# A change to a kernel

A Trainium2 kernel in Tile for eight cores. Each change is traced through the code before it is run; then its result is given, and at the end why.

## The inputs

From the reference program:

~~~python
kernel_name = 'mk_xattn_ffn_d1_seqx_r4_265d83'
~~~

The reference program's inputs, by name, type and shape, before any split over the cores:

~~~text
x: bfloat16 [16, 128, 256]
ctx_1024: bfloat16 [16, 128, 256]
L0_xattn_igate_kernel: bfloat16 [768, 8]
L0_xattn_igate_bias: bfloat16 [8]
L0_xattn_fgate_kernel: bfloat16 [768, 8]
L0_xattn_fgate_bias: bfloat16 [8]
L0_ffn_switch_w: bfloat16 [256, 8]
L0_ffn_switch_b: bfloat16 [8]
L0_ffn_w1: bfloat16 [8, 256, 1024]
L0_ffn_b1: bfloat16 [8, 1024]
L0_ffn_w2: bfloat16 [8, 1024, 256]
L0_ffn_b2: bfloat16 [8, 256]
~~~

## The kernel

This version passes the check below.

~~~python
import math
from concourse import mybir
from concourse.libnrt import CoreAddress, get_dma_mask_from_physical, logical_to_physical_core_id
A = mybir.AluOpType
AF = mybir.ActivationFunctionType
AX = mybir.AxisListType
F32 = mybir.dt.float32
BF = mybir.dt.bfloat16
U32 = mybir.dt.uint32
I16 = mybir.dt.int16
I32 = mybir.dt.int32
EN = mybir.EngineType
NEG = -1.0e30
def input_shard_spec():
    m = ("core_a", "core_b", "hbm")
    return {"x": (m, None, None), "ctx_1024": (m, None, None)}
def kernel(tc, ins, outs):
    nc = tc.nc
    with (
        tc.sbuf_pool(name="const", bufs=1) as cp,
        tc.sbuf_pool(name="work", bufs=2) as wp,
        tc.psum_pool(name="psT", bufs=2) as ppT,
        tc.psum_pool(name="psL", bufs=4) as ppL,
        tc.psum_pool(name="psQ", bufs=2) as ppQ,
        tc.manual_schedule(engines={EN.PE, EN.Activation, EN.DVE, EN.Pool, EN.SP}),
    ):
        body(tc, nc, ins, outs[0], cp, wp, {"T": ppT, "L": ppL, "Q": ppQ})
def body(tc, nc, ins, out, cp, wp, pools):
    V, S_, G_, P_ = nc.vector, nc.scalar, nc.gpsimd, nc.tensor
    cnt = [0]
    def sb(shape, dt, name):
        return cp.tile(shape, dt, name=name)
    def wk(shape, dt, name, b):
        return wp.tile(shape, dt, name=f"{name}{b}", tag=name)
    def ps(shape, dt, tag):
        cnt[0] += 1
        return pools[tag].tile(shape, dt, tag=tag, name=f"ps{cnt[0]}")
    S_.preload_act_table_set("natural_log_exp_and_others")
    xt = sb([128, 2, 256], BF, "xt")
    ct = sb([128, 2, 256], BF, "ct")
    wg = sb([128, 2, 6, 32], BF, "wg")
    gbr = sb([2, 2, 32], BF, "gbr")
    swb = sb([128, 2, 8], BF, "swb")
    sbb = sb([1, 8], BF, "sbb")
    b1r = sb([64, 128], BF, "b1r")
    b2t = sb([8, 256], BF, "b2t")
    w1t = sb([128, 8, 2, 1024], BF, "w1t")
    w2t = sb([128, 8, 8, 256], BF, "w2t")
    def load(o, i):
        nc.sync.dma_start(out=o, in_=i)
    def load_w1(e):
        load(w1t[:, e], ins["L0_ffn_w1"][e].rearrange("(k p) f -> p k f", p=128))
    def load_w2(e, f0=0, f1=8):
        load(w2t[:, e, f0:f1], ins["L0_ffn_w2"][e].rearrange("(k p) d -> p k d", p=128)[:, f0:f1])
    ones = sb([128, 128], BF, "ones")
    zb = sb([128, 256], BF, "zb")
    onesf = sb([128, 128], F32, "onesf")
    eps5 = sb([128, 1], F32, "eps5")
    kz = sb([128, 4, 2, 2, 128], BF, "kz")
    vext = sb([128, 2, 8, 41], BF, "vext")
    every = [sb([128, 8, 256], BF, f"every{b}") for b in range(2)]
    V.memset(ones[:], 1.0)
    V.memset(zb[:], 0.0)
    NM = sb([128, 128], BF, "NM")
    V.memset(NM[64:128, :], 0.0)
    V.memset(wg[:], 0.0)
    V.memset(gbr[:], 0.0)
    V.memset(onesf[:], 1.0)
    V.memset(eps5[:], 1e-5)
    V.memset(vext[:, :, :, 32:33], 1.0)
    V.memset(kz[:].bitcast(U32), 0)
    load(xt[:], ins["x"].rearrange("b p d -> p b d"))
    load(ct[:], ins["ctx_1024"].rearrange("b p d -> p b d"))
    load(wg[:, 0, :, 0:8], ins["L0_xattn_igate_kernel"].rearrange("(k p) h -> p k h", p=128))
    load(wg[:, 1, :, 0:8], ins["L0_xattn_fgate_kernel"].rearrange("(k p) h -> p k h", p=128))
    load_w1(0)
    for g, nm in enumerate(("L0_xattn_igate_bias", "L0_xattn_fgate_bias")):
        load(gbr[g : g + 1, :, 0:8], ins[nm].rearrange("(o h) -> o h", o=1).unsqueeze(1).to_broadcast([1, 2, 8]))
    load(swb[:], ins["L0_ffn_switch_w"].rearrange("(k p) e -> p k e", p=128))
    load_w2(0)
    load(sbb[:], ins["L0_ffn_switch_b"].rearrange("(o e) -> o e", o=1))
    load_w1(1)
    load(b1r[:], ins["L0_ffn_b1"].rearrange("e (k f) -> (e k) f", f=128))
    load(b2t[:], ins["L0_ffn_b2"][:, :])
    load_w2(1)
    for e in range(2, 6):
        load_w1(e)
        load_w2(e)
    load_w1(6)
    load_w1(7)
    load_w2(6)
    for f in (0, 2, 4, 6):
        load_w2(7, f, f + 2)
    ident = sb([128, 128], BF, "ident")
    G_.affine_select(out=ident[:], in_=ones[:], pattern=[[-1, 128]], compare_op=A.is_equal, fill=0.0, base=0, channel_multiplier=1)
    maskneg = sb([128, 128], BF, "maskneg")
    G_.affine_select(out=maskneg[:], in_=zb[:, 0:128], pattern=[[1, 128]], compare_op=A.is_ge, fill=NEG, base=0, channel_multiplier=-1)
    gsel = sb([2, 2, 128], BF, "gsel")
    G_.affine_select(out=gsel[:], in_=ones[0:2, :].unsqueeze(1).to_broadcast([2, 2, 128]), pattern=[[-1, 2], [0, 128]], compare_op=A.is_equal, fill=0.0, base=0, channel_multiplier=1)
    hmask = sb([128, 4], BF, "hmask")
    G_.affine_select(out=hmask[:], in_=ones[:, 0:4], pattern=[[-32, 4]], compare_op=A.is_ge, fill=0.0, base=0, channel_multiplier=1)
    G_.affine_select(out=hmask[:], in_=hmask[:], pattern=[[32, 4]], compare_op=A.is_ge, fill=0.0, base=31, channel_multiplier=-1)
    ident_f = sb([128, 128], F32, "ident_f")
    G_.affine_select(out=ident_f[:], in_=onesf[:], pattern=[[-1, 128]], compare_op=A.is_equal, fill=0.0, base=0, channel_multiplier=1)
    tri = sb([128, 128], BF, "tri")
    G_.affine_select(out=tri[:], in_=ones[:], pattern=[[1, 128]], compare_op=A.is_ge, fill=0.0, base=0, channel_multiplier=-1)
    iota = sb([128, 512], I16, "iota")
    iota8 = sb([128, 8], F32, "iota8")
    sel2 = sb([128, 64], BF, "sel2")
    xn = sb([128, 2, 256], BF, "xn")
    st = sb([128, 2, 6], F32, "st")
    mv = sb([128, 2, 2], F32, "mv")
    rs1 = sb([128, 2], F32, "rs1")
    xT = sb([128, 2, 2, 128], BF, "xT")
    kT = sb([128, 2, 2, 128], BF, "kT")
    qT = sb([128, 2, 2, 128], BF, "qT")
    px = ps([128, 2, 2, 128], F32, "T")
    pk = ps([128, 2, 2, 128], BF, "T")
    gp = ps([64, 2, 128], F32, "L")
    pl = [ps([128, 4, 128], F32, "L") for _ in range(3)]
    mneg4 = maskneg[:].unsqueeze(1).to_broadcast([128, 4, 128])
    def warm(n, t):
        for _ in range(n):
            P_.matmul(t, lhsT=zb[:, 0:128], rhs=zb[:], start=True, stop=True)
    def prefill(i):
        P_.matmul(pl[i][:], lhsT=ident[:], rhs=mneg4, start=True, stop=False)
    warm(8, pl[0][:, 0:2, :])
    for b in range(2):
        for k in range(2):
            P_.matmul(px[:, b, k, :], lhsT=xt[:, b, k * 128 : (k + 1) * 128], rhs=ident[:], start=True, stop=True)
    for b in range(2):
        for k in range(2):
            P_.transpose(pk[:, b, k, :], ct[:, b, k * 128 : (k + 1) * 128], ident[:])
    warm(2, pl[0][:, 0:2, :])
    P_.matmul(gp[:], lhsT=zb[0:1, 0:64], rhs=zb[0:1, :], start=True, stop=False)
    for b in range(2):
        V.bn_stats(st[:, b, :], xt[:, b, :])
    for b in range(2):
        V.bn_aggr(mv[:, b, :], st[:, b, :])
    S_.activation(rs1[:], mv[:, :, 1], AF.Ln, bias=eps5[:])
    S_.activation(rs1[:], rs1[:], AF.Exp, scale=-0.5)
    S_.copy(xT[:], px[:])
    V.tensor_copy(kT[:], pk[:])
    for b in range(2):
        V.tensor_scalar(out=xn[:, b, :], in0=xt[:, b, :], scalar1=mv[:, b, 0:1], scalar2=rs1[:, b : b + 1], op0=A.subtract, op1=A.mult)
    V.tensor_copy(kz[96:128, 3], kT[96:128])
    G_.tensor_copy(kz[0:32, 0], kT[0:32])
    G_.tensor_copy(kz[32:64, 1], kT[32:64])
    S_.copy(kz[64:96, 2], kT[64:96])
    pq = [ps([128, 2, 128], BF, "T") for _ in range(2)]
    def gate(g, kb, src, last=False):
        for b in range(2):
            P_.matmul(gp[32 * b : 32 * b + 32, g, :], lhsT=wg[:, g, kb, :], rhs=src[:, b, kb % 2, :], start=False, stop=last)
    for kb in (2, 4):
        for g in (1, 0):
            gate(g, kb, kT)
    for b in range(2):
        for k in range(2):
            P_.transpose(pq[b][:, k, :], xn[:, b, k * 128 : (k + 1) * 128], ident[:])
    V.tensor_copy(qT[:, 0], pq[0][:])
    S_.copy(qT[:, 1], pq[1][:])
    for kb in (3, 5):
        for g in (1, 0):
            gate(g, kb, kT)
    P_.matmul(gp[:], lhsT=gbr[:].rearrange("p a b -> p (a b)"), rhs=gsel[:].rearrange("p a b -> p (a b)"), start=False, stop=False)
    for g in (1, 0):
        for kb in (0, 1):
            gate(g, kb, qT, last=(g == 0 and kb == 1))
    V.tensor_tensor(sel2[:], ident[:, 0:64], ident[:, 64:128], op=A.add)
    az = sb([64, 128], F32, "az")
    mz = sb([64, 128], F32, "mz")
    S_.activation(az[:], gp[:, 1, :], AF.Abs)
    S_.activation(az[:], az[:], AF.Exp, scale=-1.0)
    S_.activation(az[:], az[:], AF.Ln, bias=1.0)
    V.tensor_scalar(out=mz[:], in0=gp[:, 1, :], scalar1=0.0, scalar2=None, op0=A.min)
    wbd = sb([128, 2, 4, 8], BF, "wbd")
    for k in range(2):
        G_.tensor_tensor(wbd[:, k], swb[:, k, :].unsqueeze(1).to_broadcast([128, 4, 8]), hmask[:].unsqueeze(2).to_broadcast([128, 4, 8]), op=A.mult)
    for b in range(2):
        G_.tensor_copy(vext[:, b, :, 0:32], ct[:, b, :].rearrange("p (h d) -> p h d", d=32))
    qks = sb([128, 4, 4, 128], BF, "qks")
    pqk = []
    def qk(b, half):
        t = ps([128, 4, 128], F32, "Q")
        pqk.append(t)
        for h in range(4):
            P_.matmul(t[:, h, :], lhsT=kz[:, h, b, half, :], rhs=qT[:, b, half, :], start=True, stop=True)
    def qkev(i):
        S_.activation(qks[:, i], pqk[i][:], AF.Copy, scale=1.0 / math.sqrt(32.0))
    qk(0, 0)
    qk(0, 1)
    prefill(0)
    prefill(1)
    prefill(2)
    pv = ps([128, 5, 32], F32, "T")
    for b in range(2):
        for k in range(2):
            P_.matmul(pv[:, 2 * b + k, :], lhsT=kT[:, b, k, :], rhs=wbd[:, k].rearrange("p a b -> p (a b)"), start=True, stop=True)
    pw = pv[:, 4, :].rearrange("p (a e) -> p a e", e=8)
    for b in range(2):
        for k in range(2):
            P_.matmul(pw[:, b, :], lhsT=xT[:, b, k, :], rhs=swb[:, k, :], start=(k == 0), stop=(k == 1))
    for k in range(2):
        P_.matmul(pw[:, 2, :], lhsT=ones[:], rhs=swb[:, k, :], start=(k == 0), stop=(k == 1))
    P_.matmul(pw[:, 3, :], lhsT=ones[0:1, :], rhs=sbb[:], start=True, stop=True)
    xw = sb([128, 4, 8], F32, "xw")
    qkev(0)
    qkev(1)
    qk(1, 0)
    qk(1, 1)
    cs = sb([64, 128], F32, "cs")
    g = sb([64, 128], F32, "g")
    M = sb([64, 128], F32, "M")
    Gt = sb([128, 128], BF, "Gt")
    cm = sb([64, 128], F32, "cm")
    V.tensor_tensor_scan(cs[:], mz[:], az[:], 0.0, op0=A.add, op1=A.subtract)
    V.tensor_tensor(g[:], gp[:, 0, :], cs[:], op=A.subtract)
    S_.copy(Gt[0:64, :], g[:])
    qkev(2)
    qkev(3)
    V.tensor_tensor_scan(M[:], g[:], g[:], -3.0e38, op0=A.max, op1=A.max)
    V.tensor_scalar(out=NM[0:64, :], in0=M[:], scalar1=-1.0, scalar2=None, op0=A.mult)
    V.tensor_tensor(Gt[64:128, :], g[:], Gt[0:64, :], op=A.subtract)
    V.tensor_tensor(cm[:], NM[0:64, :], cs[:], op=A.subtract)
    V.tensor_copy(vext[:, :, :, 33:41], pv[:, 0:4, :].rearrange("p (b k) (h e) -> p b (k h) e", b=2, e=8))
    V.tensor_copy(xw[:], pw)
    CT = [wk([128, 8, 128], BF, "CT", b) for b in range(2)]
    E = sb([128, 64], F32, "E")
    D = {}
    def logd(b, half):
        t = pl[2 * b + half]
        h0 = 32 * b + 4 * half
        for h in range(4):
            P_.matmul(t[:, h, :], lhsT=ident[:, h0 + h : h0 + h + 1].to_broadcast([128, 128]), rhs=NM[:], start=False, stop=False)
        P_.matmul(t[:], lhsT=Gt[:], rhs=sel2[:, h0 : h0 + 4].unsqueeze(2).to_broadcast([128, 4, 128]), start=False, stop=True)
    def expd(b, half):
        D[b, half] = wk([128, 4, 128], BF, "D", f"{b}{half}")
        S_.activation(D[b, half][:], pl[2 * b + half][:], AF.Exp)
    def cmul(b, half):
        V.tensor_tensor(CT[b][:, 4 * half : 4 * half + 4, :], qks[:, 2 * b + half], D[b, half][:], op=A.mult)
    pn = [None, None]
    def num(b):
        pn[b] = ps([128, 8, 41], F32, "T")
        for h in range(8):
            P_.matmul(pn[b][:, h, :], lhsT=CT[b][:, h, :], rhs=vext[:, b, h, :], start=True, stop=True)
    G_.iota(iota[:], pattern=[[1024, 8], [1, 64]], base=1, channel_multiplier=0)
    G_.iota(iota8[:], pattern=[[1, 8]], base=0, channel_multiplier=0, allow_small_or_imprecise_dtypes=True)
    for b in range(2):
        G_.memset(every[b][:].bitcast(U32), 0)
    x1 = sb([128, 2, 256], BF, "x1")
    xn2 = sb([128, 2, 256], BF, "xn2")
    sq, ss, n1, vv, hn, mv2, st2, rs2, nb2, tp, tr = ({} for _ in range(11))
    lg, m8, i8, nm, ix, p1, pc = ({} for _ in range(7))
    oh = sb([128, 2, 8], BF, "oh")
    S = sb([128, 2, 512], BF, "S")
    es = sb([128, 2], F32, "es")
    prob = sb([128, 2], F32, "prob")
    phl = sb([128, 2, 2], BF, "phl")
    ohp = sb([128, 2, 8], BF, "ohp")
    pslot = sb([128, 4], F32, "pslot")
    def norm_1(b):
        n1[b] = wk([128, 8], F32, "n1", b)
        V.scalar_tensor_tensor(out=n1[b][:], in0=pn[b][:, :, 32], scalar=1e-6, in1=E[:, 32 * b : 32 * b + 8], op0=A.subtract, op1=A.max, reverse0=True)
    def norm_2(b):
        V.scalar_tensor_tensor(out=n1[b][:], in0=pn[b][:, :, 32], scalar=1e-6, in1=n1[b][:], op0=A.add, op1=A.max)
    def norm_3(b):
        V.scalar_tensor_tensor(out=n1[b][:], in0=n1[b][:], scalar=1e-6, in1=n1[b][:], op0=A.mult, op1=A.mult)
    def square(b):
        sq[b] = wk([128, 8, 32], F32, "sq", b)
        S_.activation(sq[b][:], pn[b][:, :, 0:32], AF.Square)
    def norm_4(b):
        ss[b] = wk([128, 8], F32, "ss", b)
        V.tensor_reduce(ss[b][:], sq[b][:], axis=AX.X, op=A.add)
    def norm_5(b):
        vv[b] = wk([128, 8], F32, "vv", b)
        V.scalar_tensor_tensor(out=vv[b][:], in0=ss[b][:], scalar=1.0 / 32.0, in1=n1[b][:], op0=A.mult, op1=A.add)
        S_.activation(vv[b][:], vv[b][:], AF.Ln)
        S_.activation(vv[b][:], vv[b][:], AF.Exp, scale=-0.5)
    def res_a(b):
        hn[b] = wk([128, 8, 32], BF, "hn", b)
        V.tensor_tensor(hn[b][:], pn[b][:, :, 0:32], vv[b][:].unsqueeze(2).to_broadcast([128, 8, 32]), op=A.mult)
    def res_b(b, eng):
        eng.tensor_tensor(x1[:, b, :], hn[b][:].rearrange("p h d -> p (h d)"), xt[:, b, :], op=A.add)
    def stat_1(b):
        st2[b] = wk([128, 6], F32, "st2", b)
        V.bn_stats(st2[b][:], x1[:, b, :])
    def stat_2(b):
        mv2[b] = wk([128, 2], F32, "mv2", b)
        V.bn_aggr(mv2[b][:], st2[b][:])
        rs2[b] = wk([128, 1], F32, "rs2", b)
        S_.activation(rs2[b][:], mv2[b][:, 1:2], AF.Ln, bias=eps5[:])
        S_.activation(rs2[b][:], rs2[b][:], AF.Exp, scale=-0.5)
    def rout_1(b):
        tp[b] = wk([128, 8, 8], F32, "tp", b)
        V.tensor_tensor(tp[b][:], pn[b][:, :, 33:41], vv[b][:].unsqueeze(2).to_broadcast([128, 8, 8]), op=A.mult)
    def rout_2(b):
        tr[b] = wk([128, 8], F32, "tr", b)
        V.tensor_reduce(tr[b][:], tp[b][:].rearrange("p h e -> p e h"), axis=AX.X, op=A.add)
    def rout_3(b):
        V.tensor_tensor(tr[b][:], tr[b][:], xw[:, b, :], op=A.add)
    def rout_4(b):
        V.scalar_tensor_tensor(out=tr[b][:], in0=xw[:, 2, :], scalar=mv2[b][:, 0:1], in1=tr[b][:], op0=A.mult, op1=A.subtract, reverse1=True)
    def rout_5(b):
        lg[b] = wk([128, 8], F32, "lg", b)
        V.scalar_tensor_tensor(out=lg[b][:], in0=tr[b][:], scalar=rs2[b][:], in1=xw[:, 3, :], op0=A.mult, op1=A.add)
    def rout_6(b):
        m8[b] = wk([128, 8], F32, "m8", b)
        V.max(m8[b][:], lg[b][:])
    def rout_7(b):
        i8[b] = wk([128, 8], U32, "i8", b)
        V.max_index(i8[b][:], m8[b][:], lg[b][:])
    def rout_8(b):
        V.tensor_scalar(out=oh[:, b, :], in0=iota8[:], scalar1=i8[b][:, 0:1], scalar2=None, op0=A.is_equal)
    def pool_a(b):
        nm[b] = wk([128, 1], F32, "nm", b)
        G_.tensor_scalar(out=nm[b][:], in0=m8[b][:, 0:1], scalar1=-1.0, scalar2=0.0, op0=A.mult, op1=A.add)
    def slot_0(b):
        ix[b] = wk([128, 1], F32, "ix", b)
        V.tensor_scalar(out=ix[b][:], in0=i8[b][:, 0:1], scalar1=1024.0, scalar2=None, op0=A.mult)
    def pexp(b):
        ex = wk([128, 8], F32, "ex", b)
        S_.activation(ex[:], lg[b][:], AF.Exp, bias=nm[b][:], accum_out=es[:, b : b + 1])
    def nbias(b):
        nb2[b] = wk([128, 1], F32, "nb2", b)
        V.tensor_scalar(out=nb2[b][:], in0=mv2[b][:, 0:1], scalar1=rs2[b][:], scalar2=-1.0, op0=A.mult, op1=A.mult)
    def xnorm(b):
        S_.activation(xn2[:, b, :], x1[:, b, :], AF.Identity, bias=nb2[b][:], scale=rs2[b][:])
    def rank(b):
        pc[b] = ps([128, 8], F32, "L")
        for j in range(b):
            P_.matmul(pc[b][:], lhsT=ones[:], rhs=oh[:, j, :], start=(j == 0), stop=False)
        P_.matmul(pc[b][:], lhsT=tri[:], rhs=oh[:, b, :], start=(b == 0), stop=True)
    def slot_1(b):
        p1[b] = wk([128, 1], F32, "p1", b)
        jk = wk([128, 8], F32, "jk", b)
        V.scalar_tensor_tensor(out=jk[:], in0=pc[b][:], scalar=1.0, in1=oh[:, b, :], op0=A.mult, op1=A.mult, accum_out=p1[b][:])
    def slot_2(b):
        V.tensor_scalar(out=S[:, b, :], in0=iota[:], scalar1=ix[b][:], scalar2=p1[b][:], op0=A.subtract, op1=A.is_equal)
    pl.append(ps([128, 4, 128], F32, "L"))
    warm(3, pl[3][:, 0:2, :])
    prefill(3)
    logd(0, 0)
    expd(0, 0)
    logd(0, 1)
    expd(0, 1)
    cmul(0, 0)
    pe = ps([128, 64], F32, "T")
    P_.transpose(pe[:], cm[:], ident_f[0:64, 0:64])
    S_.activation(E[:], pe[:], AF.Exp)
    logd(1, 0)
    expd(1, 0)
    logd(1, 1)
    cmul(0, 1)
    num(0)
    expd(1, 1)
    cmul(1, 0)
    V.tensor_scalar(out=E[:], in0=E[:], scalar1=1e18, scalar2=1e-6, op0=A.min, op1=A.add)
    cmul(1, 1)
    num(1)
    dm = ps([128, 4, 128], F32, "L")
    warm(48, dm[:, 0:2, :])
    square(0)
    square(1)
    norm_1(0)
    norm_4(0)
    norm_2(0)
    norm_1(1)
    norm_3(0)
    norm_2(1)
    norm_5(0)
    norm_4(1)
    norm_3(1)
    res_a(0)
    norm_5(1)
    res_b(0, G_)
    rout_1(0)
    rout_2(0)
    res_a(1)
    rout_3(0)
    rout_1(1)
    res_b(1, V)
    stat_1(0)
    rout_2(1)
    stat_2(0)
    stat_1(1)
    stat_2(1)
    rout_3(1)
    rout_4(0)
    rout_5(0)
    nbias(0)
    xnorm(0)
    rout_6(0)
    rout_4(1)
    rout_5(1)
    nbias(1)
    xnorm(1)
    rout_6(1)
    rout_7(0)
    pool_a(0)
    pexp(0)
    rout_7(1)
    rout_8(0)
    rank(0)
    rout_8(1)
    rank(1)
    most = ps([128, 8], F32, "L")
    for b in range(2):
        P_.matmul(most[:], lhsT=ones[:], rhs=oh[:, b, :], start=(b == 0), stop=(b == 1))
    warm(5, dm[:, 0:2, :])
    slot_0(0)
    slot_0(1)
    slot_1(0)
    slot_1(1)
    pool_a(1)
    pexp(1)
    slot_2(0)
    slot_2(1)
    S_.preload_act_table(AF.Gelu_apprx_tanh)
    pb = ps([128, 64], BF, "T")
    P_.transpose(pb[:], b1r[:], ident[0:64, 0:64])
    b1t = sb([128, 64], F32, "b1t")
    xs = sb([128, 2, 8, 64], BF, "xs")
    pd = [ps([128, 8, 64], F32, "Q") for _ in range(2)]
    for c in range(2):
        for k in range(2):
            for b in range(2):
                P_.matmul(pd[k][:, 4 * c : 4 * c + 4], lhsT=xn2[:, b, k * 128 : (k + 1) * 128], rhs=S[:, b, 256 * c : 256 * c + 256], start=(b == 0), stop=(b == 1))
    S_.copy(xs[:, 0, 0:4], pd[0][:, 0:4])
    V.tensor_copy(xs[:, 1, 0:4], pd[1][:, 0:4])
    V.tensor_copy(b1t[:], pb[:])
    S_.copy(xs[:, 0, 4:8], pd[0][:, 4:8])
    V.tensor_copy(xs[:, 1, 4:8], pd[1][:, 4:8])
    mostf = sb([128, 1], F32, "mostf")
    mosti = sb([128, 1], I32, "mosti")
    V.tensor_reduce(mostf[:], most[:], axis=AX.X, op=A.max)
    V.tensor_copy(mosti[:], mostf[:])
    V.reciprocal(prob[:], es[:])
    V.tensor_copy(phl[:, :, 0], prob[:])
    V.tensor_tensor(phl[:, :, 1], prob[:], phl[:, :, 0], op=A.subtract)
    V.tensor_tensor(ohp[:], oh[:], prob[:].unsqueeze(2).to_broadcast([128, 2, 8]), op=A.mult)
    ST = sb([128, 2, 4, 128], BF, "ST")
    ohT = sb([8, 2, 128], BF, "ohT")
    hT = {}
    phs = {}
    def up(e):
        phs[e] = ps([128, 8, 64], F32, "L")
        for f in range(8):
            for k in range(2):
                P_.matmul(phs[e][:, f, :], lhsT=w1t[:, e, k, f * 128 : (f + 1) * 128], rhs=xs[:, k, e, :], start=(k == 0), stop=(k == 1))
    def act(e):
        q, j = divmod(e, 2)
        if j == 0:
            hT[q] = wk([128, 2, 8, 64], BF, "hT", q)
        hb = wk([128, 8, 64], F32, "hb", e)
        V.tensor_tensor(hb[:], phs[e][:], b1t[:, e * 8 : e * 8 + 8].unsqueeze(2).to_broadcast([128, 8, 64]), op=A.add)
        S_.activation(hT[q][:, j], hb[:], AF.Gelu_apprx_tanh)
    ysd = {}
    def down(q):
        py = ps([128, 256], F32, "Q")
        for f in range(8):
            for j in range(2):
                P_.matmul(py[64 * j : 64 * j + 64, :], lhsT=hT[q][:, j, f, :], rhs=w2t[:, 2 * q + j, f, :], start=(f == 0), stop=(f == 7))
        ysd[q] = [wk([128, 128], BF, f"ys{c}", q) for c in range(2)]
        for c in range(2):
            V.tensor_scalar(out=ysd[q][c][:], in0=py[:, 128 * c : 128 * c + 128], scalar1=pslot[:, q : q + 1], scalar2=None, op0=A.mult)
    def combine(q):
        for c in range(2):
            for b in range(2):
                P_.matmul(acc[b][:, 128 * c : 128 * c + 128], lhsT=ST[:, b, q, :], rhs=ysd[q][c][:], start=False, stop=(q == 3 and c == 1))
    up(0)
    up(1)
    act(0)
    act(1)
    for b in range(2):
        t = ps([128, 4, 128], BF, "L")
        for q in range(4):
            P_.transpose(t[:, q, :], S[:, b, q * 128 : (q + 1) * 128], ident[:])
        S_.copy(ST[:, b], t[:])
    po = ps([8, 2, 128], BF, "Q")
    for b in range(2):
        P_.transpose(po[:, b, :], ohp[:, b, :], ident[:])
    pp = ps([128, 4, 2], F32, "Q")
    for q in range(4):
        for b in range(2):
            P_.matmul(pp[:, q, :], lhsT=S[:, b, q * 128 : (q + 1) * 128], rhs=phl[:, b, :], start=(b == 0), stop=(b == 1))
    V.tensor_copy(ohT[:], po[:])
    V.tensor_reduce(pslot[:], pp[:], axis=AX.X, op=A.add)
    up(2)
    act(2)
    up(3)
    act(3)
    acc = [ps([128, 256], F32, "T") for _ in range(2)]
    for b in range(2):
        P_.matmul(acc[b][:], lhsT=ident[:], rhs=x1[:, b, :], start=True, stop=False)
        P_.matmul(acc[b][:], lhsT=ohT[:, b, :], rhs=b2t[:], start=False, stop=False)
    down(0)
    up(4)
    act(4)
    up(5)
    act(5)
    combine(0)
    down(1)
    up(6)
    act(6)
    up(7)
    act(7)
    combine(1)
    down(2)
    down(3)
    combine(2)
    combine(3)
    ot = [sb([128, 256], BF, f"ot{b}") for b in range(2)]
    V.tensor_copy(ot[0][:], acc[0][:])
    S_.copy(ot[1][:], acc[1][:])
    pieces = [(0, range(1, 4)), (1, range(1, 4)), (0, range(4, 8)), (1, range(4, 8))]
    ov = out.rearrange("(r b) p d -> p b r d", r=8)
    with tc.collective(replica_groups=[list(range(8))], shared_outs=[every[0][:], every[1][:]], sems=4) as cc:
        for arm in tc.SwitchCoreId([EN.Pool], n=128):
            me = arm.logical % 8
            phys = [logical_to_physical_core_id(arm.logical - me + r, arm.node_id_4) for r in range(8)]
            dst = CoreAddress.from_physical(phys[0])
            masks = [get_dma_mask_from_physical(p, phys[0]) for p in phys]
            if me == 0:
                cc.wait_entry_barrier(synchronizes=[every[0][:], every[1][:]])
            for sem, (b, senders) in zip(cc.sems, pieces):
                if me == 0:
                    cc.wait_inc(sem, sum(bin(masks[r]).count("1") for r in senders), acquire=[every[b][:, senders[0] : senders[-1] + 1, :]])
                elif me in senders:
                    cc.remote_dma(out_ap=every[b][:, me, :], in_ap=ot[b][:], remote_sem=sem, pid=dst.pnc, routing_id=dst.rid, dma_engine_mask=masks[me])
    for b in range(2):
        nc.sync.dma_start(out=ov[:, b, 0, :], in_=ot[b][:])
    for b, senders in pieces:
        lo, hi = senders[0], senders[-1] + 1
        nc.sync.dma_start(out=ov[:, b, lo:hi, :], in_=every[b][:, lo:hi, :])
~~~

## The check

Each version is built for the chip and then run in the instruction-level simulator with its race detector on. The run must end, and the outputs must be finite and agree with the reference within bounds. A version can fail by a data race, a semaphore race, a deadlock, NaN or inf, wrong values, a read of memory that it has not written, or a refusal by the build. The simulator fills memory that was never written with NaN and refuses most reads of bytes that still belong to an earlier tile. Tile gives a tile its slot at its first write; tiles of one tag take their slots in the order in which the code first writes them, while other ready work may be reordered; a deadlock over slots is found when the kernel is built.

## Change 1, to the kernel above

~~~diff
--- before.py
+++ after.py
@@ -43,7 +43,7 @@
     swb = sb([128, 2, 8], BF, "swb")
     sbb = sb([1, 8], BF, "sbb")
     b1r = sb([64, 128], BF, "b1r")
-    b2t = sb([8, 256], BF, "b2t")
+    b2t = sb([128, 256], BF, "b2t")
     w1t = sb([128, 8, 2, 1024], BF, "w1t")
     w2t = sb([128, 8, 8, 256], BF, "w2t")
     def load(o, i):
@@ -69,6 +69,7 @@
     V.memset(eps5[:], 1e-5)
     V.memset(vext[:, :, :, 32:33], 1.0)
     V.memset(kz[:].bitcast(U32), 0)
+    V.memset(b2t[:], 0.0)
     load(xt[:], ins["x"].rearrange("b p d -> p b d"))
     load(ct[:], ins["ctx_1024"].rearrange("b p d -> p b d"))
     load(wg[:, 0, :, 0:8], ins["L0_xattn_igate_kernel"].rearrange("(k p) h -> p k h", p=128))
@@ -81,7 +82,7 @@
     load(sbb[:], ins["L0_ffn_switch_b"].rearrange("(o e) -> o e", o=1))
     load_w1(1)
     load(b1r[:], ins["L0_ffn_b1"].rearrange("e (k f) -> (e k) f", f=128))
-    load(b2t[:], ins["L0_ffn_b2"][:, :])
+    load(b2t[0:8, :], ins["L0_ffn_b2"][:, :])
     load_w2(1)
     for e in range(2, 6):
         load_w1(e)
@@ -256,7 +257,8 @@
     es = sb([128, 2], F32, "es")
     prob = sb([128, 2], F32, "prob")
     phl = sb([128, 2, 2], BF, "phl")
-    ohp = sb([128, 2, 8], BF, "ohp")
+    ohp = sb([128, 2, 128], BF, "ohp")
+    G_.memset(ohp[:], 0.0)
     pslot = sb([128, 4], F32, "pslot")
     def norm_1(b):
         n1[b] = wk([128, 8], F32, "n1", b)
@@ -358,20 +360,24 @@
     cmul(1, 1)
     num(1)
     dm = ps([128, 4, 128], F32, "L")
-    warm(48, dm[:, 0:2, :])
+    pb = ps([128, 64], BF, "Q")
+    P_.transpose(pb[:], b1r[:], ident[0:64, 0:64])
+    b1t = sb([128, 64], F32, "b1t")
+    warm(30, dm[:, 0:2, :])
     square(0)
     square(1)
     norm_1(0)
     norm_4(0)
     norm_2(0)
+    norm_3(0)
     norm_1(1)
-    norm_3(0)
+    norm_5(0)
     norm_2(1)
-    norm_5(0)
     norm_4(1)
     norm_3(1)
+    norm_5(1)
+    S_.copy(b1t[:], pb[:])
     res_a(0)
-    norm_5(1)
     res_b(0, G_)
     rout_1(0)
     rout_2(0)
@@ -380,18 +386,22 @@
     rout_1(1)
     res_b(1, V)
     stat_1(0)
-    rout_2(1)
     stat_2(0)
     stat_1(1)
+    rout_2(1)
     stat_2(1)
+    acc = [ps([128, 256], F32, "T") for _ in range(2)]
+    for b in range(2):
+        P_.matmul(acc[b][:], lhsT=ident[:], rhs=x1[:, b, :], start=True, stop=False)
+    warm(14, dm[:, 0:2, :])
     rout_3(1)
     rout_4(0)
+    rout_4(1)
     rout_5(0)
     nbias(0)
     xnorm(0)
+    rout_5(1)
     rout_6(0)
-    rout_4(1)
-    rout_5(1)
     nbias(1)
     xnorm(1)
     rout_6(1)
@@ -406,7 +416,7 @@
     most = ps([128, 8], F32, "L")
     for b in range(2):
         P_.matmul(most[:], lhsT=ones[:], rhs=oh[:, b, :], start=(b == 0), stop=(b == 1))
-    warm(5, dm[:, 0:2, :])
+    warm(4, dm[:, 0:2, :])
     slot_0(0)
     slot_0(1)
     slot_1(0)
@@ -415,100 +425,116 @@
     pexp(1)
     slot_2(0)
     slot_2(1)
-    S_.preload_act_table(AF.Gelu_apprx_tanh)
-    pb = ps([128, 64], BF, "T")
-    P_.transpose(pb[:], b1r[:], ident[0:64, 0:64])
-    b1t = sb([128, 64], F32, "b1t")
-    xs = sb([128, 2, 8, 64], BF, "xs")
-    pd = [ps([128, 8, 64], F32, "Q") for _ in range(2)]
-    for c in range(2):
-        for k in range(2):
-            for b in range(2):
-                P_.matmul(pd[k][:, 4 * c : 4 * c + 4], lhsT=xn2[:, b, k * 128 : (k + 1) * 128], rhs=S[:, b, 256 * c : 256 * c + 256], start=(b == 0), stop=(b == 1))
-    S_.copy(xs[:, 0, 0:4], pd[0][:, 0:4])
-    V.tensor_copy(xs[:, 1, 0:4], pd[1][:, 0:4])
-    V.tensor_copy(b1t[:], pb[:])
-    S_.copy(xs[:, 0, 4:8], pd[0][:, 4:8])
-    V.tensor_copy(xs[:, 1, 4:8], pd[1][:, 4:8])
     mostf = sb([128, 1], F32, "mostf")
     mosti = sb([128, 1], I32, "mosti")
+    V.reciprocal(prob[:], es[:])
     V.tensor_reduce(mostf[:], most[:], axis=AX.X, op=A.max)
-    V.tensor_copy(mosti[:], mostf[:])
-    V.reciprocal(prob[:], es[:])
-    V.tensor_copy(phl[:, :, 0], prob[:])
-    V.tensor_tensor(phl[:, :, 1], prob[:], phl[:, :, 0], op=A.subtract)
-    V.tensor_tensor(ohp[:], oh[:], prob[:].unsqueeze(2).to_broadcast([128, 2, 8]), op=A.mult)
-    ST = sb([128, 2, 4, 128], BF, "ST")
-    ohT = sb([8, 2, 128], BF, "ohT")
-    hT = {}
-    phs = {}
-    def up(e):
+    G_.tensor_tensor(ohp[:, :, 0:8], oh[:], prob[:].unsqueeze(2).to_broadcast([128, 2, 8]), op=A.mult)
+    G_.tensor_copy(phl[:, :, 0], prob[:])
+    G_.tensor_tensor(phl[:, :, 1], prob[:], phl[:, :, 0], op=A.subtract)
+    G_.tensor_copy(mosti[:], mostf[:])
+    def scatter(So, xs, split):
+        for c, (lo, hi) in enumerate(split):
+            n = hi - lo
+            for k in range(2):
+                pd = ps([128, n, 64], F32, "Q" if c == 0 else "L")
+                for b in range(2):
+                    P_.matmul(pd[:], lhsT=xn2[:, b, k * 128 : (k + 1) * 128], rhs=So[:, b, 64 * lo : 64 * hi], start=(b == 0), stop=(b == 1))
+                if k == 0:
+                    S_.copy(xs[:, k, lo:hi], pd[:])
+                else:
+                    V.tensor_copy(xs[:, k, lo:hi], pd[:])
+    def slots_T(So, ST, pslot):
+        for b in range(2):
+            t = ps([128, 4, 128], BF, "L")
+            for q in range(4):
+                P_.transpose(t[:, q, :], So[:, b, q * 128 : (q + 1) * 128], ident[:])
+            S_.copy(ST[:, b], t[:])
+        pq_ = ps([128, 4, 2], F32, "Q")
+        for q in range(4):
+            for b in range(2):
+                P_.matmul(pq_[:, q, :], lhsT=So[:, b, q * 128 : (q + 1) * 128], rhs=phl[:, b, :], start=(b == 0), stop=(b == 1))
+        V.tensor_reduce(pslot[:], pq_[:], axis=AX.X, op=A.add)
+    phs, hT, ysd = {}, {}, {}
+    def up(e, xs):
         phs[e] = ps([128, 8, 64], F32, "L")
         for f in range(8):
             for k in range(2):
                 P_.matmul(phs[e][:, f, :], lhsT=w1t[:, e, k, f * 128 : (f + 1) * 128], rhs=xs[:, k, e, :], start=(k == 0), stop=(k == 1))
-    def act(e):
+    def act(e, tag=""):
         q, j = divmod(e, 2)
         if j == 0:
-            hT[q] = wk([128, 2, 8, 64], BF, "hT", q)
-        hb = wk([128, 8, 64], F32, "hb", e)
+            hT[q] = wp.tile([128, 2, 8, 64], BF, name=f"hT{q}{tag}", tag="hT")
+        hb = wp.tile([128, 8, 64], F32, name=f"hb{e}{tag}", tag="hb")
         V.tensor_tensor(hb[:], phs[e][:], b1t[:, e * 8 : e * 8 + 8].unsqueeze(2).to_broadcast([128, 8, 64]), op=A.add)
         S_.activation(hT[q][:, j], hb[:], AF.Gelu_apprx_tanh)
-    ysd = {}
-    def down(q):
+    def down(q, pslot, tag=""):
         py = ps([128, 256], F32, "Q")
         for f in range(8):
             for j in range(2):
                 P_.matmul(py[64 * j : 64 * j + 64, :], lhsT=hT[q][:, j, f, :], rhs=w2t[:, 2 * q + j, f, :], start=(f == 0), stop=(f == 7))
-        ysd[q] = [wk([128, 128], BF, f"ys{c}", q) for c in range(2)]
+        ysd[q] = [wp.tile([128, 128], BF, name=f"ys{c}{q}{tag}", tag=f"ys{c}") for c in range(2)]
         for c in range(2):
             V.tensor_scalar(out=ysd[q][c][:], in0=py[:, 128 * c : 128 * c + 128], scalar1=pslot[:, q : q + 1], scalar2=None, op0=A.mult)
-    def combine(q):
+    def combine(q, ST, last=False):
         for c in range(2):
             for b in range(2):
-                P_.matmul(acc[b][:, 128 * c : 128 * c + 128], lhsT=ST[:, b, q, :], rhs=ysd[q][c][:], start=False, stop=(q == 3 and c == 1))
-    up(0)
-    up(1)
+                P_.matmul(acc[b][:, 128 * c : 128 * c + 128], lhsT=ST[:, b, q, :], rhs=ysd[q][c][:], start=False, stop=(last and c == 1))
+    xs = sb([128, 2, 8, 64], BF, "xs")
+    ST = sb([128, 2, 4, 128], BF, "ST")
+    ohT = sb([128, 2, 128], BF, "ohT")
+    scatter(S, xs, [(0, 2), (2, 8)])
+    S_.preload_act_table(AF.Gelu_apprx_tanh)
+    up(0, xs)
     act(0)
+    up(1, xs)
     act(1)
-    for b in range(2):
-        t = ps([128, 4, 128], BF, "L")
-        for q in range(4):
-            P_.transpose(t[:, q, :], S[:, b, q * 128 : (q + 1) * 128], ident[:])
-        S_.copy(ST[:, b], t[:])
-    po = ps([8, 2, 128], BF, "Q")
+    slots_T(S, ST, pslot)
+    po = ps([128, 2, 128], BF, "Q")
     for b in range(2):
         P_.transpose(po[:, b, :], ohp[:, b, :], ident[:])
-    pp = ps([128, 4, 2], F32, "Q")
-    for q in range(4):
-        for b in range(2):
-            P_.matmul(pp[:, q, :], lhsT=S[:, b, q * 128 : (q + 1) * 128], rhs=phl[:, b, :], start=(b == 0), stop=(b == 1))
     V.tensor_copy(ohT[:], po[:])
-    V.tensor_reduce(pslot[:], pp[:], axis=AX.X, op=A.add)
-    up(2)
+    up(2, xs)
     act(2)
-    up(3)
+    up(3, xs)
     act(3)
-    acc = [ps([128, 256], F32, "T") for _ in range(2)]
-    for b in range(2):
-        P_.matmul(acc[b][:], lhsT=ident[:], rhs=x1[:, b, :], start=True, stop=False)
+    for b in range(2):
         P_.matmul(acc[b][:], lhsT=ohT[:, b, :], rhs=b2t[:], start=False, stop=False)
-    down(0)
-    up(4)
+    down(0, pslot)
+    down(1, pslot)
+    full = nc.values_load(mosti[0:1, 0:1], engines=[EN.PE, EN.Activation, EN.DVE], min_val=0, max_val=256)
+    with tc.If(full > 64):
+        for p in range(1, 4):
+            So = wp.tile([128, 2, 512], BF, name=f"So{p}", tag="So", bufs=1)
+            xso = wp.tile([128, 2, 8, 64], BF, name=f"xso{p}", tag="xso", bufs=1)
+            STo = wp.tile([128, 2, 4, 128], BF, name=f"STo{p}", tag="STo", bufs=1)
+            pso = wp.tile([128, 4], F32, name=f"pso{p}", tag="pso", bufs=1)
+            pp1 = wp.tile([128, 2], F32, name=f"pp1{p}", tag="pp1", bufs=1)
+            for b in range(2):
+                V.tensor_scalar(out=pp1[:, b : b + 1], in0=p1[b][:], scalar1=-64.0 * p, scalar2=None, op0=A.add)
+                V.tensor_scalar(out=So[:, b, :], in0=iota[:], scalar1=ix[b][:], scalar2=pp1[:, b : b + 1], op0=A.subtract, op1=A.is_equal)
+            scatter(So, xso, [(0, 8)])
+            slots_T(So, STo, pso)
+            for q in range(4):
+                for e in (2 * q, 2 * q + 1):
+                    up(e, xso)
+                    act(e, f"o{p}")
+                down(q, pso, f"o{p}")
+                combine(q, STo)
+    up(4, xs)
     act(4)
-    up(5)
+    up(5, xs)
     act(5)
-    combine(0)
-    down(1)
-    up(6)
+    combine(0, ST)
+    up(6, xs)
     act(6)
-    up(7)
+    combine(1, ST)
+    up(7, xs)
     act(7)
-    combine(1)
-    down(2)
-    down(3)
-    combine(2)
-    combine(3)
+    down(2, pslot)
+    down(3, pslot)
+    combine(2, ST)
+    combine(3, ST, last=True)
     ot = [sb([128, 256], BF, f"ot{b}") for b in range(2)]
     V.tensor_copy(ot[0][:], acc[0][:])
     S_.copy(ot[1][:], acc[1][:])
~~~

### Trace

1. The diff, hunk by hunk.
 - `b2t` grows from [8,256] to [128,256], with a `V.memset` to zero, and its load goes to `b2t[0:8, :]`.
 - `ohp` grows to [128,2,128], with a `G_.memset`.
 - `pb` moves from PSUM tag T to tag Q and earlier; `b1t` is now copied by ScalarE. The `warm` counts change.
 - `norm_*`, `stat_*` and `rout_*` calls are reordered. `acc` (tag T) and its x1 matmuls move up before `rout_3(1)`.
 - `ohp`, `phl` and `mosti` move to GpSimd.
 - `scatter` and `slots_T` become functions; the main scatter is split (0,2),(2,8) over tags Q and L.
 - `phs, hT, ysd` are shared dicts; `act`, `down` and `combine` take tags, `pslot` and `ST`.
 - `down(0)` and `down(1)` come before a new `tc.If(full > 64)` holding three passes p=1..3; `combine(0, ST)` and `combine(1, ST)` come after it.

2. `b2t` and `ohp`. Is any row of the 128-row contraction unwritten? `V.memset(b2t[:], 0.0)` covers all 128 rows, then the load overwrites rows 0..7. `G_.memset(ohp[:], 0.0)` covers columns 8..127, and columns 0..7 come from `G_.tensor_tensor(ohp[:, :, 0:8], ...)`. The transpose into `po` [128,2,128] BF is 512 bytes, within one bank. `ohT` is copied whole. Rows 8..127 contribute 0·0, so the b2 term is unchanged.

3. `pb` on tag Q, two slots. The order of first writes is qk(0,0), qk(0,1), qk(1,0), qk(1,1), pb. The slot pb needs is freed by `qkev(0)`, which stands earlier. `b1r` is loaded well before. `S_.copy(b1t[:], pb[:])` is ScalarE reading PSUM, which is allowed, and it precedes the first `act`.

4. `acc` on tag T, two slots. Preceding T tiles are pv, pe, pn[0], pn[1]. acc[0] takes the slot of pn[0], whose last reader is `rout_1(0)`; acc[1] takes that of pn[1], whose last readers are `res_a(1)` and `rout_1(1)`. All stand before the acc matmuls, and `x1` is written by `res_b(0, G_)` and `res_b(1, V)` before them. No later tile asks for tag T, so holding both to the end blocks nothing.

5. The reordered small calls. norm_3(0) follows norm_2(0); norm_5(0) follows norm_4(0) and norm_3(0); norm_5(1) follows norm_4(1) and norm_3(1), and res_a follows both. `rout_2(1)` still precedes `rout_3(1)`, and `rout_4(1)` has mv2[1] from stat_2(1). Every producer precedes its consumer.

6. GpSimd moves. The Trainium skill's PSUM page says GpSimd cannot touch PSUM. The operands here are ohp, oh, prob, phl, mosti and mostf, all SBUF; `most`, which is PSUM, is read by `V.tensor_reduce`. They are legal.

7. Main scatter. The Q tiles are [128,2,64] F32, 512 bytes; the L tiles are [128,6,64], 1536 bytes. L order is dm, pc0, pc1, most, then two pd tiles. The first pd needs dm's slot, and dm's last use is `warm(4, ...)` above; the second needs pc0's, last read by `slot_1(0)`. Columns 0..127 and 128..511 tile the 512 slots, so xs is complete.

8. Registers: `full` loads `mosti[0:1, 0:1]` on PE, Activation and DVE. The body of the If issues only on P_, S_ and V, which matches. How `values_load` and the `bufs=1` argument behave is not printed.

9. Shared dicts across the If. `phs[4..7]` and `hT[2]`, `hT[3]` are set again after the If by `up(4..7)` and `act(4)`, `act(6)`, so they are fresh. Is `ysd` also refreshed? Only `down` assigns it: `ysd[q] = [wp.tile(...)]`. After the If only `down(2, pslot)` and `down(3, pslot)` run, so `ysd[0]` and `ysd[1]` are not.

10. Running Python by hand. Before the If, `down(0, pslot)` and `down(1, pslot)` set ysd[0]=ys00 and ysd[1]=ys01. At p=1 the loop calls `down(q, pso, "o1")` for q=0..3, replacing ysd[0] with ys00o1. p=2 replaces it with ys00o2, and p=3 with ys00o3; ysd[1] ends as ys01o3. The code is traced whether or not the branch is taken at run time. Thus `combine(0, ST)` after the If reads ys00o3, not the main path's ys00, and `combine(1, ST)` reads ys01o3.

11. Slots of tag `ys0`, in pool `wp` with bufs=2.
 - Main: ys00 in slot 0, ys01 in slot 1. Nothing reads them any more, so they release after their writes.
 - p=1: q=0 to slot 0, q=1 to slot 1, q=2 to slot 0 after `combine(0, STo)`, q=3 to slot 1. The rebinding at p=2 means these have no later readers. p=2 runs likewise.
 - p=3: ys00o3 takes slot 0 and ys01o3 slot 1. Their accessors include the matmuls of `combine(0, ST)` and `combine(1, ST)` after the If.
 - p=3, q=2: ys02o3 is first written by `V.tensor_scalar` inside the If and needs a slot. Slot 0 is released only once `combine(0, ST)` has run, slot 1 only once `combine(1, ST)` has.

12. Can the reads be hoisted? The If is scheduled as one unit, and instructions outside cannot be interleaved with those within it. `combine(0, ST)` stands after it on the PE. So the write of ys02o3 waits for matmuls that wait for the If containing that write. Tag `ys1` has the same knot. The cycle depends on no timing and no input data.

13. Other slots in the If: Q and L tiles are consumed within each pass; So, xso, STo, pso and pp1 have bufs=1, and each pass's readers precede the next pass's writes. None adds a cycle.

14. Weighing. Were the slots free, the post-If combines would read the wrong tile, unwritten when the branch is skipped. That would appear only at run time. The slot cycle on `ys0` and `ys1` is met first, since slots are allocated while the kernel is built, and it holds on every schedule. The forecast is a deadlock over slots found by the build.

Verdict before the run: it deadlocks (chance of passing: 3 in 100).

### Result

The version deadlocked.

~~~text
concourse.bass_interp.DeadlockException: Deadlock detected!
Tile ys02o3_1599 (needed by I-1601, InstTensorScalarPtr from kernel.py::478) is waiting for a slot of tag 'ys0' of pool 'work' (bufs=2); all of that tag's slots are held by ys00o3_1467, ys01o3_1533.
If the tiles on a line above must be live at the same time, raise bufs= for their tag or give some of them another tag.
Core 0, ins I-1602, InstTensorScalarPtr from kernel.py::478 deadlocked waiting for instruction I-1601, InstTensorScalarPtr from kernel.py::478 to start in instruction I-1602
Core 0, ins I-1603, InstMatmult from kernel.py::482 deadlocked waiting for instruction I-1601, InstTensorScalarPtr from kernel.py::478 to complete in instruction I-1603
Core 0, ins I-1604, InstMatmult from kernel.py::482 deadlocked waiting for instruction I-1601, InstTensorScalarPtr from kernel.py::478 to complete in instruction I-1604
Core 0, ins I-1604, InstMatmult from kernel.py::482 deadlocked waiting for instruction I-1603, InstMatmult from kernel.py::482 to start in instruction I-1604
Core 0, ins I-1605, InstMatmult from kernel.py::482 deadlocked waiting for instruction I-1603, InstMatmult from kernel.py::482 to start in instruction I-1605
Core 0, ins I-1606, InstMatmult from kernel.py::482 deadlocked waiti
~~~

## Trying a fix

Steps 9 to 12 found this: tag 'ys0' (bufs=2) is held by ys00o3_1467 and ys01o3_1533, blocking ys02o3_1599. A repair must use ys00 and ys01 before the If rebinds `ysd`; moving both combines ahead also mends `ys1`, while `bufs=3` would leave wrong reads.

~~~diff
--- before.py
+++ after.py
@@ -503,4 +503,6 @@
     down(0, pslot)
     down(1, pslot)
+    combine(0, ST)
+    combine(1, ST)
     full = nc.values_load(mosti[0:1, 0:1], engines=[EN.PE, EN.Activation, EN.DVE], min_val=0, max_val=256)
     with tc.If(full > 64):
@@ -526,8 +528,6 @@
     up(5, xs)
     act(5)
-    combine(0, ST)
     up(6, xs)
     act(6)
-    combine(1, ST)
     up(7, xs)
     act(7)
~~~

The main combines now read ys00 and ys01 before the If. Inside it every ys tile is read by its own pass's `combine`, so two slots suffice. `ST` and the opening matmuls of `acc` already stand earlier, and `stop` stays with the last combine. The same addends remain, though their order changes. The risk is an If or `values_load` fault that the deadlock hid; the other slot chains look sound, which makes a pass likely. Chance of passing: 84 in 100.

The patched version passed the check.

The pass confirms that using ys00 and ys01 before the If removes the deadlock. It does not test the two moves separately, nor was the patched version run on a chip. The patch cures the fault. It gives up the change's placing of these combines among `up(5)` to `up(7)`. A separate dict with its own ys tags for the branch could have kept those places, so the words "A repair must use ys00 and ys01 before the If rebinds `ysd`" are too strict: the later combines need only keep the main path's tiles, with enough slots for all that are live.

## Why change 1 failed

Python traces the body of `with tc.If(full > 64):` whatever `full` will be, so a dict assigned there stays rebound afterwards. A tile holds its slot until its last accessor, and Tile's rule that an If is scheduled as one unit keeps readers after it, when they read a tile written inside it, from moving ahead of a write inside it. The kernel before the change had no If, assigned each `ysd[q]` once, and ran `combine(0)` and `combine(1)` before `down(2)`.

On a chip. The build stops while the instructions are being ordered, so no program exists and nothing reaches a chip.

The trace in hindsight. The forecast was right. Steps 9 to 12 decided it: the rebinding of `ysd`, then the slot count for p=3. Step 3 is false in "The slot pb needs is freed by `qkev(0)`": pb is the fifth tile from qk(0,0) on, so with two slots it follows qk(1,0), read by `qkev(2)`, which also stands earlier. Step 12's claim for tag `ys1` follows from the code, but the message names only `ys0`. Step 14's second fault, the later combines reading the wrong tile, was not run; the patched version lacks it, because both combines come before the rebinding. Step 8 left `values_load` and the `bufs=1` argument open; the patched version keeps both and passes.

To carry over. When a helper that stores tiles in a shared dict is also called inside a Tile If, check which tile each later reader gets after tracing the body, and count the slots of that tag with every tile that stays live across the If.
